# A change to a kernel

A Trainium2 kernel in raw Bass. Each change is traced through the code before it is run; then its result is given, and at the end why.

## The inputs

From the reference program:

~~~python
kernel_name = 'mk_xattn_ffn_d1_seqx_r4_ca4cc9'
~~~

The reference program's inputs, by name, type and shape:

~~~text
x: float32 [2, 512, 256]
ctx_1024: float32 [2, 1024, 256]
L0_xattn_W_Q: float32 [256, 256]
L0_xattn_b_Q: float32 [256]
L0_xattn_W_K: float32 [256, 256]
L0_xattn_b_K: float32 [256]
L0_xattn_W_V: float32 [256, 256]
L0_xattn_b_V: float32 [256]
L0_xattn_W_O: float32 [256, 256]
L0_xattn_b_O: float32 [256]
L0_ffn_router_w: float32 [8, 256]
L0_ffn_router_bias: float32 [8]
L0_ffn_sw1: float32 [256, 512]
L0_ffn_sw3: float32 [256, 512]
L0_ffn_sw2: float32 [512, 256]
L0_ffn_ew1: float32 [8, 256, 256]
L0_ffn_ew2: float32 [8, 256, 256]
~~~

## The kernel

This version passes the check below. Parts that the changes do not touch are left out, as marked.

~~~python
from contextlib import ExitStack
import concourse.bass as bass
from concourse import mybir
F32 = mybir.dt.float32
F32R = mybir.dt.float32r
BF16 = mybir.dt.bfloat16
ALU = mybir.AluOpType
ACT = mybir.ActivationFunctionType
AX = mybir.AxisListType
P = 128
B, S, T, D = 2, 512, 1024, 256
NH, DK = 16, 16
NE, HS = 8, 512
N = 512
KT = D // P
GH = 4
NG = B * NH // GH
HG = NH // GH
QT = S // P
KP = T // P // 2
UG = GH * KP
NU = NG * UG
H_LEAD = 6
LEAD = 22
TERMS = 6
KROWS = TERMS * DK
EPS = 1e-5
BF16_ONES = 1.0 + 2.0 ** -9 - 2.0 ** -16
SLOTS = 3
PR = 8
HR = 7
EW = 6
def xattn_ffn(nc, x, ctxT, wqT, wkT, wvT, woP, smalls, bias_rows, sw1, sw3, sw2, ew1, ew2, out):
    splits = [("w", 0), ("c", 0, 0), ("c", 0, 1), ("w", 1), ("w", 2), ("c", 1, 0), ("c", 1, 1)]
    jobs = [("T", 0, 0, 0), ("T", 0, 1, 0), ("K", 0, 0, 0), ("K", 0, 0, 1), ("Q", 0, 0, 0),
            ("K", 0, 1, 0), ("K", 0, 1, 1), ("Q", 0, 1, 0)] + [("V", 0, i, 0) for i in range(4)]
    jobs += [("T", 1, 0, 0), ("T", 1, 1, 0)]
    for m in range(2):
        jobs += [("K", 1, m, 0), ("K", 1, m, 1), ("Q", 1, m, 0)]
    jobs += [("B", 0, 0, 0)] + [("V", 1, i, 0) for i in range(4)]
    NJ = len(jobs)
    LAST_KQ = jobs.index(("Q", 1, 1, 0))
    POOL_MID = 9
    kq_jobs = [j for j in jobs if j[0] in "KQ"]
    kq_of = {j: c for c, j in enumerate(kq_jobs)}
    def job_frees(i, upto):
        return sum(1 for n in range(upto) if n % 4 == i)
    def around_unit(n):
        todo = []
        m = n + LEAD
        if m < NU:
            todo += [("max", m)]
        if n % 2 == 1 and n >= 5:
            q = n // 4 - 1
            if q < NU // 4:
                todo += [("pv", q, (n % 4) // 2)]
        if n % UG == 11 and n // UG + 1 < NG:
            todo += [("negmax", n // UG + 1)]
        g, r = n // UG - 1, n % UG
        if 0 <= g < NG:
            if r == 3:
                todo += [("evac", g)]
            if r == 5:
                todo += [("recip", g)]
            if g < NG - 1:
                if r == 9:
                    todo += [("sums", g)]
                if r == 10:
                    todo += [("norm", g)]
                if r == 14 and g % HG == HG - 1:
                    todo += [("oproj_part", g // HG), ("oproj", g // HG)]
        i = n - NU + H_LEAD
        if 0 <= i < H_LEAD:
            todo += [("h_part", i // 4, i % 4 // KT, i % KT)]
        r = n - 6 * UG
        if 1 <= r <= 4:
            todo += [("stats2", 0, r - 1)]
        if r == 5:
            todo += [("var2", 0)]
        if r == 6:
            todo += [("rstd2", 0)]
        if r == 11:
            todo += [("norm2", 0)]
        if r == 14:
            todo += [("xpose2", 0)]
        if 16 <= r <= 19:
            todo += [("logits", 0, r - 16)]
        if r == 22:
            todo += [("router", 0)]
        return todo
    steps = [("stats", 0), ("split", 0), ("rstd", 0), ("split", 1), ("norm1", 0), ("split", 2), ("split", 3)]
    steps += [("job", 0), ("job", 1), ("job", 2), ("mid", 0), ("mid", 1), ("split", 4), ("job", 3), ("mid", 2), ("job", 4)]
    steps += [("mid", 3), ("mid", 4), ("stats", 1), ("job", 5), ("rstd", 1), ("job", 6), ("mid", 5)]
    steps += [("norm1", 1), ("ones", 0), ("job", 7), ("split", 5), ("mid", 6), ("split", 6), ("mid", 7), ("ones", 1)]
    m = 0
    for n in range(8, NJ):
        steps.append(("job", n))
        if n == 13:
            steps.append(("wo",))
        for _ in range(min(2 if n >= 10 else 0, UG - m)):
            steps.append(("max", m))
            m += 1
        if n > 8 and n != LAST_KQ + 1:
            steps.append(("mid", n - 1))
        if n == LAST_KQ:
            steps += [("mid", n)] + [("max", i) for i in range(m, UG)] + [("negmax", 0)]
            m = UG
        if n > LAST_KQ:
            steps.append(("max", m))
            m += 1
    steps += [("mid", NJ - 1), ("clear",), ("ones", 2)] + [("max", i) for i in range(m, LEAD)]
    for n in range(NU + 6):
        if n < NU:
            steps.append(("unit", n))
        steps += around_unit(n)
    pairs = [(tb, k) for tb in range(2) for k in range(4 + NE)]
    steps += [("h_part", i // 4, i % 4 // KT, i % KT) for i in range(H_LEAD, 14)]
    steps += [("h", 0), ("h", 1), ("sums", NG - 1), ("norm", NG - 1)]
    steps += [("oproj_part", 1)] + [("h_part", 3, 1, kt) for kt in range(KT)]
    steps += [("h", 2), ("h", 3), ("oproj", 1)]
    for p in range(4, len(pairs)):
        tb, k = pairs[p]
        if p == 6:
            steps += [("stats2", 1, t) for t in range(4)]
        if p == 7:
            steps += [("var2", 1), ("rstd2", 1)]
        if p == 8:
            steps += [("norm2", 1)]
        steps.append(("h", p))
        if p == 10:
            steps += [("xpose2", 1)]
        if p in (13, 14, 15):
            steps += [("logits", 1, p - 13)]
        if p == 15:
            steps += [("logits", 1, 3), ("router", 1)]
# ... lines 136 to 141 left out
    steps.append(("y", 2 * (NE + 1) - 1))
    ring_at = {}
    for st in steps:
        if st[0] in ("max", "negmax", "sums", "oproj_part", "xpose2", "y"):
            ring_at[st] = len(ring_at)
        if st[0] == "logits" and st[2] == 0:
            ring_at[("router", st[1])] = len(ring_at)
        if st[0] == "oproj_part":
            ring_at[("oproj", st[1])] = ring_at.pop(st)
        if st[0] == "h_part" and st[1] < 2 and st[2:] == (0, 0):
            ring_at[("h", st[1])] = len(ring_at)
    def y_of_entry(i):
        tb, k = i // (4 + 2 * NE), i % (4 + 2 * NE)
        return tb * (NE + 1) + (0 if k < 4 else 1 + (k - 4) // 2)
    def entry_of_pair(p):
        tb, k = pairs[p]
        return tb * (4 + 2 * NE) + (k if k < 4 else 4 + 2 * (k - 4))
    NSW = 6
    NCH = NSW + 2 * 2 * NE
    sw_src = [sw1[0:P, :], sw1[P:D, :], sw3[0:P, :], sw3[P:D, :],
              sw2[0:2 * P, :].rearrange("(k p) n -> p k n", p=P), sw2[2 * P:, :].rearrange("(k p) n -> p k n", p=P)]
    EARLY = NSW + EW
    def chunk_src(c):
        if c < NSW:
            return sw_src[c]
        q = (c - NSW) // 2 % NE
        return (ew1, ew2)[(c - NSW) % 2][q].rearrange("(k p) n -> p k n", p=P)
    with ExitStack() as ctx:
        def sb(name, shape, dt):
            return ctx.enter_context(nc.sbuf_tensor(name, shape, dt))
        def sem(name):
            return ctx.enter_context(nc.semaphore(name))
        psum = ctx.enter_context(nc.psum_tensor("psum", [P, 8, N], F32))
        bank = [psum[:, i, :] for i in range(8)]
        acc = bank[3]
        x_sb = sb("x_sb", [P, 8, D], F32)
        R1 = sb("R1", [P, 8, 1024], F32R)
        SWH = sb("SWH", [P, NSW, 1024], F32R)
        WH = sb("WH", [P, 10, N], F32R)
        XT = sb("XT", [P, 8, N], F32R)
        PB = sb("PB", [P, PR, 2 * N], F32)
        VA = sb("VA", [P, B, 8, NH, DK + 1], F32)
        QS = [sb(f"QS{i}", [P, GH, S], BF16) for i in range(SLOTS)]
        KS = [sb(f"KS{i}", [P, GH, T], BF16) for i in range(SLOTS)]
        RAW = sb("RAW", [P, 2, N], F32)
        TMP = sb("TMP", [P, 4, N], F32)
        PARTS = sb("PARTS", [P, 2, 3, N], BF16)
        parts = [PARTS[:, 0], PARTS[:, 1],
                 RAW[:, :, :].bitcast(BF16).rearrange("p a b -> p (a b)")[:, 0:3 * N].rearrange("p (i n) -> p i n", i=3)]
        small = sb("small", [P, 4 + HG + KT * NE], F32)
        bqk, bv_sb = small[:, 0:4], small[:, 4:4 + HG]
        rw_raw = small[:, 4 + HG:].rearrange("p (k e) -> p k e", k=KT)
        rows = sb("rows", [P, D + NE], F32)
        bo_sb, rb_sb = rows[:, 0:D], rows[:, D:]
        rw = sb("rw", [P, 2, KT, NE], F32R)
        ident = sb("ident", [P, P], F32)
        identb = sb("identb", [P, P], BF16)
        sel = sb("sel", [P, P], F32)
        stats = sb("stats", [P, 8, 6], F32)
        mv = sb("mv", [P, 8, 2], F32)
        ve = sb("ve", [P, 8], F32)
# ... lines 203 to 205 left out
        nt2 = sb("nt2", [P, 8], F32)
        rstd = sb("rstd", [P, 8], F32)
        negm = sb("negm", [P, 2, GH, QT], F32)
        nhl = sb("nhl", [P, 2, QT, 2, GH], BF16)
# ... lines 210 to 216 left out
        wraw = PB[:, 4:6, :].rearrange("p a b -> p (a b)").rearrange("p (w k n) -> p w k n", w=4, k=KT)
        woraw = PB[:, 6, :].rearrange("p (g n) -> p g n", g=HG)
        R1f = R1[:, :, :].rearrange("p a b -> p (a b)")
        ctx_hl = [R1f[:, i * 4096:(i + 1) * 4096].rearrange("p (k t) -> p k t", k=KT) for i in range(2)]
        w_hl = [[WH[:, 2 * w + i, :].rearrange("p (k n) -> p k n", k=KT) for i in range(2)] for w in range(3)]
        WK, WQ, WV = 0, 1, 2
        wo_hl = [WH[:, 6 + 2 * i:8 + 2 * i, :].rearrange("p a b -> p (a b)").rearrange("p (g n) -> p g n", g=HG)
                 for i in range(2)]
        xt_hl = [XT[:, 4 * i:4 * i + 4, :].rearrange("p (k b) n -> p k b n", b=2) for i in range(2)]
        U, RC, RU = TMP[:, 0, :], TMP[:, 1, :], TMP[:, 3, :]
        ao = [[WH[:, 2 * i + u, :] for u in range(2)] for i in range(3)] + [[XT[:, 1, :], XT[:, 3, :]]]
        hid = [[R1[:, 6 + i, u * N:(u + 1) * N] for u in range(2)] for i in range(2)]
        hid += [[WH[:, 2 * i + u, :] for u in range(2)] for i in range(5)]
        nrow = RU[0:2 * GH, :].bitcast(BF16).rearrange("p (b n) -> p b n", b=2)
        rt = QS[2][:, :, :].bitcast(F32).rearrange("p a b -> p (a b)")[:, 0:12 * 8 * NE]\
            .rearrange("p (i t e) -> p i t e", i=12, e=NE)
        qs_d = nc.dram_tensor("qs_d", (B, 2, 3, 2, DK, GH, S), BF16, kind="Internal").ap()
        ks_d = nc.dram_tensor("ks_d", (B, 2, 3, 2, DK, GH, T), BF16, kind="Internal").ap()
# ... lines 235 to 239 left out
        ld_rows = sem("ld_rows")
        consts = sem("consts")
        const_step = sem("const_step")
        ones = sem("ones")
# ... lines 244 to 263 left out
        ring_full = sem("ring_full")
        ring_empty = sem("ring_empty")
        negm_ready = sem("negm_ready")
        scores_done = sem("scores_done")
        exp_done = sem("exp_done")
        pv_done = sem("pv_done")
        u_ready = sem("u_ready")
        a_hi = sem("a_hi")
        a_lo = sem("a_lo")
        bo_added = sem("bo_added")
# ... lines 274 to 279 left out
        ru_loaded = sem("ru_loaded")
        ru_zero = sem("ru_zero")
        rt_exp = sem("rt_exp")
        h_full = sem("h_full")
# ... lines 284 to 288 left out
        def ring_bank(st, i=0):
            return bank[4 + 2 * (ring_at[st] % 2) + i]
        def h_bank(p, i):
            return ring_bank(("h", p), i) if p < 2 else bank[2 * (p % 2) + i]
        def kq_count(b, m):
            return 3 * (2 * b + m)
        @block.sync
        def _(sp):
# ... lines 297 to 329 left out
            def load_bias(g):
                sp.wait_ge(ring_empty, ring_at[("negmax", g)] + 1)
                for c in range(2):
                    sp.dma_start(QS[g % SLOTS][KROWS + c:KROWS + c + 1, :, :],
                                 nrow[GH * c:GH * c + GH, g % 2, :]).then_inc(bias_loaded[g % 2], 16)
            def load_chunk(c):
                if c == 0:
                    sp.wait_ge(kq_stored[11], 16)
                if c >= 2:
                    sp.wait_ge(w_split, c - 1)
                dst = RAW[:, c % 2, :]
                if c >= 4:
                    dst = dst.rearrange("p (k n) -> p k n", k=2)
                sp.dma_start(dst, chunk_src(c)).then_inc(wraw_loaded[c % 2], 16)
# ... lines 344 to 355 left out
            for g in range(NG):
                if g + 1 < NG:
                    load_bias(g + 1)
                if g + SLOTS < NG:
                    load_stack(g + SLOTS)
                sp.wait_ge(u_ready, g + 1)
                sp.dma_start(sums16[:, :], U[DK::32, :]).then_inc(su_loaded, 16)
                sp.wait_ge(su_recip, g + 1)
                sp.dma_start(RU[DK::32, :], rsum16[:, :]).then_inc(ru_loaded, 16)
                for c in range(2 * g, min(2 * g + 2, EARLY)):
                    load_chunk(c)
            for c in range(EARLY, NCH):
                load_chunk(c)
            for tb in range(2):
                sp.wait_ge(ring_empty, ring_at[("y", (tb + 1) * (NE + 1) - 1)] + 1)
                sp.dma_start(out.rearrange("(t p) d -> p t d", p=P)[:, 4 * tb:4 * tb + 4, :],
                             x_sb[:, 4 * tb:4 * tb + 4, :]).then_inc(stored, 16)
            sp.wait_ge(stored, 32)
        @block.gpsimd
        def _(pool):
            k = 0
            for t in (ident, identb, sel):
                pool.memset(t[:, :], 0.0).then_inc(const_step, 1)
            pool.wait_ge(const_step, 3)
            for t in (ident, identb):
                pool.affine_select(out=t[:, :], in_=t[:, :], compare_op=ALU.not_equal, fill=1.0, base=0,
                                   pattern=[[-1, P]], channel_multiplier=1).then_inc(consts, 1)
            sv = sel[:, :].rearrange("p (a i) -> p a i", a=4)
            pool.affine_select(out=sv, in_=sv, compare_op=ALU.not_equal, fill=1.0, base=-DK,
                               pattern=[[-32, 4], [0, 32]], channel_multiplier=1).then_inc(consts, 1)
            pool.memset(RU, 0.0).then_inc(ru_zero, 1)
            pool.memset(VA[:, :, :, :, DK:DK + 1], 1.0).then_inc(consts, 1)
            for e in range(NE):
                pool.memset(desc[:, e:e + 1], float(NE - e)).then_inc(consts, 1)
            thirds = 0
            for st in steps:
                if st[0] == "split" and splits[st[1]][0] == "c":
                    _, b, tb = splits[st[1]]
                    c0 = b * T + tb * N
# ... lines 395 to 397 left out
                    lows = 2 * b + tb + 1
                elif st[0] == "mid" and jobs[st[1]][0] in "KQ":
                    n = st[1]
                    c = kq_of[jobs[n]]
                    if c >= POOL_MID:
                        pool.wait_ge(kq_hi, c + 1)
                        pool.wait_ge(job_free[n % 4], n // 4 + 1)
                        pool.tensor_tensor(TMP[:, c % 3, :], TMP[:, c % 3, :], parts[c % 3][:, 0, :], ALU.subtract)\
                            .then_inc(kq_rest, 1)
                        pool.wait_ge(kq_rest, c - POOL_MID + 1)
                        pool.tensor_scalar(parts[c % 3][:, 1, :], TMP[:, c % 3, :], 1.0, 1.0, ALU.mult, ALU.mult)\
                            .then_inc(kq_mid, 1)
# ... lines 410 to 413 left out
                elif st[0] == "ones":
                    pool.wait_ge(consts, 3 + 1 + NE)
                    pool.wait_ge(kq_split, thirds)
                    pool.wait_ge(ctx_lo, lows)
# ... lines 418 to 435 left out
            def split_chunk(c):
# ... lines 437 to 439 left out
                else:
# ... lines 441 to 444 left out
                    if c >= EARLY:
                        q = (c - EARLY) // 2
                        pool.wait_ge(ring_full, ring_at[("y", q // NE * (NE + 1) + 1 + q % NE)] + 1)
                pool.tensor_scalar(hi, RAW[:, c % 2, :], 1.0, 1.0, ALU.mult, ALU.mult).then_inc(pool_chain, 1)
                pool.wait_ge(pool_chain, 3 + c)
                pool.tensor_tensor(lo, RAW[:, c % 2, :], raw(hi), ALU.subtract).then_inc(w_split, 1)
            for g in range(NG):
                for c in range(2 * g, min(2 * g + 2, EARLY)):
                    split_chunk(c)
                pool.wait_ge(a_hi, g + 1)
                pool.tensor_tensor(ao[g % HG][1], RC, raw(ao[g % HG][0]), ALU.subtract).then_inc(a_lo, 1)
            for c in range(EARLY, NCH):
                split_chunk(c)
        @block.scalar
        def _(act):
            def deviation(n, ts):
                act.wait_ge(var_ready, n)
                act.activation(std[:, ts], ve[:, ts], ACT.Sqrt).then_inc(std_ready, 1)
            def split_high(i):
                it = splits[i]
                if it[0] == "w":
                    act.wait_ge(ld_w[it[1]], 16)
                    act.activation(w_hl[it[1]][0], wraw[:, it[1]], ACT.Copy).then_inc(split_hi, 1)
                else:
                    act.wait_ge(ld_ctx[it[2] if it[1] == 0 else 2], 16)
                    c0 = it[1] * T + it[2] * N
                    act.activation(ctx_hl[0][:, :, c0:c0 + N], craw[:, :, c0:c0 + N], ACT.Copy).then_inc(split_hi, 1)
            def job(n):
                kind, b, m, tb = jobs[n]
                if kind == "T":
                    act.wait_ge(jobs_done, n + 1)
                    act.activation(xt_hl[0][:, m, b, :], bank[n % 4][:, :], ACT.Copy).then_inc(xt_hi, 1)
                if kind == "V":
                    act.wait_ge(jobs_done, n + 1)
                    act.activation(VA[:, b, 2 * m:2 * m + 2, :, 0:DK],
                                   bank[n % 4].rearrange("p (t h d) -> p t h d", t=2, h=NH), ACT.Copy)\
                       .then_inc(job_free[n % 4], 1)
                if kind in "KQ":
                    c = kq_of[jobs[n]]
                    act.wait_ge(jobs_done, n + 1)
                    if c == 0:
                        act.wait_ge(ld_small, 16)
                    if c >= 3:
                        act.wait_ge(kq_split, c - 2)
                        act.wait_ge(kq_stored[c - 3], 16)
                    bias = bqk[:, m:m + 1] if kind == "Q" else bqk[:, 2 + m:3 + m]
                    act.activation(TMP[:, c % 3, :], bank[n % 4][:, :], ACT.Identity, bias=bias).then_inc(kq_hi, 1)
                    act.activation(parts[c % 3][:, 0, :], bank[n % 4][:, :], ACT.Identity, bias=bias)\
                        .then_inc(job_free[n % 4], 1)
            def unit(n):
                if n >= PR:
                    act.wait_ge(pv_done, 2 * (n // 4) - 2)
                elif n == 0:
                    act.wait_ge(pool_split, 2)
                    act.wait_ge(w_lo, 3)
                    act.wait_ge(ctx_lo, 4)
                for i in range(2):
                    act.wait_ge(scores_done, 2 * n + i + 1)
                    act.activation(PB[:, n % PR, i * N:(i + 1) * N], bank[(2 * n + i) % 3], ACT.Exp,
                                   scale=DK ** -0.5).then_inc(exp_done, 1)
            def hidden(p):
                tb, k = pairs[p]
                if p < 2:
                    act.wait_ge(ring_full, ring_at[("h", p)] + 1)
                else:
                    act.wait_ge(h_full, p - 1)
                if p == 0:
                    act.wait_ge(pv_done, 2 * (NU // 4 - 1))
                for i in range(1 if k < 4 else 2):
                    e = entry_of_pair(p) + i
                    if e >= 4:
                        act.wait_ge(ht_ready, e - 3)
                    act.activation(PB[:, e % 4, N:], h_bank(p, i), ACT.Silu if k < 4 else ACT.Gelu)\
                       .then_inc(g_ready, 1)
            for st in steps:
                if st[0] == "split":
                    split_high(st[1])
                elif st[0] == "job":
                    job(st[1])
                elif st[0] in ("rstd", "rstd2"):
                    deviation(st[1] + (1 if st[0] == "rstd" else 3), slice(4 * st[1], 4 * st[1] + 4))
                elif st[0] == "unit":
                    unit(st[1])
                elif st[0] == "evac":
                    g = st[1]
                    act.wait_ge(pv_done, 2 * (g + 1) * KP)
                    if g:
                        act.wait_ge(ring_empty, ring_at[("sums", g - 1)] + 1)
                    else:
                        act.wait_ge(kq_split, len(kq_jobs))
                        act.wait_ge(acc_zero, 1)
                    act.activation(U, acc, ACT.Copy).then_inc(u_ready, 1)
                elif st[0] == "norm":
                    g = st[1]
                    act.wait_ge(ring_empty, ring_at[("sums", g)] + 1)
                    if g == 0:
                        act.wait_ge(jobs_done, NJ)
                    if g == HG:
                        act.wait_ge(ring_full, ring_at[("oproj", 0)] + 1)
                    act.activation(ao[g % HG][0], RC, ACT.Copy).then_inc(a_hi, 1)
                elif st[0] == "xpose2":
                    b = st[1]
                    act.wait_ge(ring_full, ring_at[st] + 1)
                    for i in range(2):
                        act.activation(xt_hl[0][:, i, b, :], ring_bank(st, i), ACT.Copy).then_inc(t2_hi, 1)
                elif st[0] == "router":
                    b = st[1]
                    act.wait_ge(rt_logits, b + 1)
                    act.activation(rt[:, 1, 4 * b:4 * b + 4], rt[:, 0, 4 * b:4 * b + 4], ACT.Exp, scale=-1.0)\
                       .then_inc(rt_exp, 1)
                elif st[0] == "h":
                    hidden(st[1])
        @block.vector
        def _(dve):
            chain = [0]
            def link(ins):
                chain[0] += 1
                ins.then_inc(dve_chain, 1)
                dve.wait_ge(dve_chain, chain[0])
            def variances(b):
                ts = slice(4 * b, 4 * b + 4)
                for t in range(4 * b, 4 * b + 4):
                    last = dve.bn_aggr(mv[:, t, :], stats[:, t, :])
                link(last)
                dve.tensor_scalar(ve[:, ts], mv[:, ts, 1], EPS, None, ALU.add).then_inc(var_ready, 1)
            def refine_rstd(n, ts):
                dve.wait_ge(std_ready, n)
                link(dve.reciprocal(rstd0[:, ts], std[:, ts]))
                link(dve.tensor_tensor(nt1[:, ts], rstd0[:, ts], rstd0[:, ts], ALU.mult))
                link(dve.tensor_tensor(nt2[:, ts], nt1[:, ts], ve[:, ts], ALU.mult))
                link(dve.tensor_scalar(nt1[:, ts], nt2[:, ts], -0.5, 1.5, ALU.mult, ALU.add))
                link(dve.tensor_tensor(rstd[:, ts], rstd0[:, ts], nt1[:, ts], ALU.mult))
            def normalise(t):
                dve.tensor_scalar(xn[:, t, :], x_sb[:, t, :], mv[:, t, 0:1], rstd[:, t:t + 1],
                                  ALU.subtract, ALU.mult).then_inc(xn_ready, 1)
            def split_low(i):
                it = splits[i]
                if it[0] == "w":
                    dve.wait_ge(split_hi, i + 1)
                    dve.tensor_tensor(w_hl[it[1]][1], wraw[:, it[1]], raw(w_hl[it[1]][0]), ALU.subtract)\
                        .then_inc(w_lo, 1)
            def job(n):
                kind, b, m, tb = jobs[n]
                if kind == "T":
                    i = 2 * b + m
                    dve.wait_ge(xt_hi, i + 1)
                    dve.tensor_tensor(xt_hl[1][:, m, b, :], bank[n % 4][:, :], raw(xt_hl[0][:, m, b, :]), ALU.subtract)\
                        .then_inc(job_free[n % 4], 1)
                if kind in "KQ" and kq_of[jobs[n]] < POOL_MID:
                    c = kq_of[jobs[n]]
                    dve.wait_ge(kq_hi, c + 1)
                    dve.wait_ge(job_free[n % 4], n // 4 + 1)
                    link(dve.tensor_tensor(TMP[:, c % 3, :], TMP[:, c % 3, :], parts[c % 3][:, 0, :], ALU.subtract))
                    dve.tensor_copy(parts[c % 3][:, 1, :], TMP[:, c % 3, :]).then_inc(kq_mid, 1)
                if kind == "B":
                    dve.wait_ge(jobs_done, n + 1)
                    dve.wait_ge(ld_rows, 16)
                    dve.tensor_tensor(bo_sb[:, :], bank[n % 4][:, 0:D], bo_sb[:, :], ALU.add)\
                       .then_inc(job_free[n % 4], 1)
            def route(st):
# ... lines 605 to 608 left out
                if b == 0:
                    dve.wait_ge(consts, 12)
                    dve.wait_ge(ld_rows, 16)
                ring_wait(st)
# ... lines 613 to 615 left out
                dve.wait_ge(rt_logits, b + 1)
                dve.tensor_copy(rs[:, 0, 0:1], lg[:, 0, 0:1]).then_inc(ring_empty, 1)
                dve.wait_ge(rt_exp, b + 1)
                bc = lambda v: v.broadcast_to([P, 4, NE])
# ... lines 620 to 625 left out
                def first_max(oh):
                    link(dve.tensor_reduce(col(0), sel_, AX.X, ALU.max))
                    link(dve.tensor_tensor(eq, sel_, bc(col(0)), ALU.is_equal))
                    link(dve.tensor_tensor(w_, eq, bc(dsv), ALU.mult))
                    link(dve.tensor_reduce(col(1), w_, AX.X, ALU.max))
                    link(dve.tensor_tensor(oh, w_, bc(col(1)), ALU.is_equal))
# ... lines 632 to 645 left out
            def hidden(p):
                tb, k = pairs[p]
                for i in range(1 if k < 4 else 2):
# ... lines 649 to 652 left out
                    if k < 4:
                        freed = ring_empty if p < 2 else h_free[p % 2]
                        dve.tensor_tensor(gt, gt, h_bank(p, 1), ALU.mult).then_inc(freed, 1)
                        dve.wait_ge(freed, ring_at[("h", p)] + 1 if p < 2 else shared_before(pairs, p))
                    if e >= HR:
                        dve.wait_ge(ring_full, ring_at[("y", y_of_entry(e - HR))] + 1)
                    elif e == 2:
                        dve.wait_ge(ring_full, ring_at[("oproj", 1)] + 1)
                    link(dve.tensor_copy(hi, gt))
                    dve.tensor_tensor(lo, gt, raw(hi), ALU.subtract).then_inc(ht_ready, 1)
            def add_y(y):
                tb, k = y // (NE + 1), y % (NE + 1)
                ring_wait(("y", y))
                for t in range(4):
# ... lines 667 to 670 left out
                    else:
                        last = dve.scalar_tensor_tensor(out=dst, in0=src, scalar=comb[:, 4 * tb + t, k - 1:k],
                                                        in1=dst, op0=ALU.mult, op1=ALU.add)
                last.then_inc(ring_empty, 1)
                dve.wait_ge(ring_empty, ring_at[("y", y)] + 1)
            def ring_wait(st):
                dve.wait_ge(ring_full, ring_at[st] + 1)
            def maxima(m):
                g, r = m // UG, m % UG
                ring_wait(("max", m))
                k0 = 4 + 2 * (ring_at[("max", m)] % 2)
                dve.tensor_reduce(negm[:, g % 2, r // QT, r % QT:r % QT + 1],
                                  psum[:, k0:k0 + 2, :].rearrange("p a n -> p (a n)"), AX.X, ALU.max, negate=True)\
                   .then_inc(ring_empty, 1)
                if r == UG - 1:
                    dve.wait_ge(ring_empty, ring_at[("max", m)] + 1)
                    nv = negm[:, g % 2].rearrange("p j q -> p q j")
                    link(dve.tensor_copy(nhl[:, g % 2, :, 0, :], nv))
                    dve.tensor_tensor(nhl[:, g % 2, :, 1, :], nv, nhl[:, g % 2, :, 0, :], ALU.subtract)\
                       .then_inc(negm_ready, 1)
            def xt_low(i, b, src):
                dve.wait_ge(t2_hi, 2 * b + i + 1)
                return dve.tensor_tensor(xt_hl[1][:, i, b, :], src, raw(xt_hl[0][:, i, b, :]), ALU.subtract)
            for st in steps:
                if st[0] == "mid":
                    job(st[1])
                elif st[0] == "clear":
                    dve.wait_ge(job_free[3], job_frees(3, NJ))
                    dve.memset(acc, 0.0).then_inc(acc_zero, 1)
                elif st[0] == "split":
                    split_low(st[1])
                elif st[0] == "stats":
                    dve.wait_ge(ld_x[st[1]], 16)
                    for t in range(4 * st[1], 4 * st[1] + 4):
                        last = dve.bn_stats(stats[:, t, :], x_sb[:, t, :])
                    link(last)
                    variances(st[1])
                elif st[0] == "norm1":
                    refine_rstd(1 + st[1], slice(4 * st[1], 4 * st[1] + 4))
                    for t in range(4 * st[1], 4 * st[1] + 4):
                        normalise(t)
                elif st[0] == "stats2":
                    b, t = st[1:]
                    dve.wait_ge(ring_empty, ring_at[("oproj", b)] + 1)
                    link(dve.bn_stats(stats[:, 4 * b + t, :], x_sb[:, 4 * b + t, :]))
                elif st[0] == "var2":
                    variances(st[1])
                elif st[0] == "norm2":
                    b = st[1]
                    if b == 0:
                        dve.wait_ge(scores_done, 2 * 6 * UG)
                    refine_rstd(3 + b, slice(4 * b, 4 * b + 4))
                    for t in range(4 * b, 4 * b + 4):
                        normalise(t)
                elif st[0] == "xpose2":
                    b = st[1]
                    ring_wait(st)
                    xt_low(0, b, ring_bank(st, 0))
                    xt_low(1, b, ring_bank(st, 1)).then_inc(ring_empty, 1)
                elif st[0] == "router":
                    route(st)
                elif st[0] == "max":
                    maxima(st[1])
                elif st[0] == "negmax":
                    g = st[1]
                    ring_wait(st)
                    src = ring_bank(st)
                    if g == 0:
                        dve.wait_ge(ru_zero, 1)
                    if g >= 2:
                        dve.wait_ge(bias_loaded[g % 2], 32 * (g // 2))
                    dve.tensor_copy(nrow[:, g % 2, :], src[0:2 * GH, :]).then_inc(ring_empty, 1)
                elif st[0] == "sums":
                    g = st[1]
                    ring_wait(st)
                    src = ring_bank(st)
                    if g:
                        dve.wait_ge(a_lo, g)
                    dve.tensor_tensor(RC, src[:, :], U, ALU.mult).then_inc(ring_empty, 1)
                elif st[0] == "recip":
                    dve.wait_ge(su_loaded, 16 * (st[1] + 1))
                    if st[1]:
                        dve.wait_ge(ru_loaded, 16 * st[1])
                    dve.reciprocal(rsum16[:, :], sums16[:, :]).then_inc(su_recip, 1)
                elif st[0] == "oproj":
                    b = st[1]
                    dve.wait_ge(bo_added, 8)
                    ring_wait(st)
                    for i in range(2):
                        t = 4 * b + 2 * i
                        dst = x_sb[:, t:t + 2, :]
                        last = dve.tensor_tensor(dst, ring_bank(st, i).rearrange("p (t n) -> p t n", t=2), dst, ALU.add)
                    last.then_inc(ring_empty, 1)
                elif st[0] == "h":
                    hidden(st[1])
                elif st[0] == "y":
                    add_y(st[1])
        @block.tensor
        def _(pe):
            def product(dst, a_hl, b_hl, first=True, last=True):
                for i, (u, v) in enumerate(((0, 0), (0, 1), (1, 0))):
                    r = pe.matmul(dst, a_hl[u], b_hl[v], start=first and i == 0, stop=last and i == 2)
                return r
            def job(n):
                kind, b, m, tb = jobs[n]
                o = bank[n % 4]
                if n >= 4:
                    pe.wait_ge(job_free[n % 4], n // 4)
                if kind == "B":
                    pe.wait_ge(ld_small, 16)
                    pe.wait_ge(ld_wo, 16)
                    for hg in range(HG):
                        r = pe.matmul(o[:, 0:D], bv_sb[:, hg:hg + 1].broadcast_to([P, P]), woraw[:, hg, :],
                                      start=(hg == 0), stop=(hg == HG - 1))
                elif kind == "T":
                    pe.wait_ge(xn_ready, 4 * b + 4)
                    pe.wait_ge(consts, 2)
                    for t in range(4):
                        r = pe.transpose(o[:, t * P:(t + 1) * P], xn[:, 4 * b + t, m * P:(m + 1) * P], ident[:, :])
                elif kind == "K":
                    pe.wait_ge(w_lo, 1)
                    pe.wait_ge(ctx_lo, 2 * b + tb + 1)
                    c0 = b * T + tb * N
                    for kt in range(KT):
                        r = product(o[:, :], [w[:, kt, m * P:(m + 1) * P] for w in w_hl[WK]],
                                    [c[:, kt, c0:c0 + N] for c in ctx_hl], kt == 0, kt == KT - 1)
                elif kind == "Q":
                    pe.wait_ge(w_lo, 2)
                    for kt in range(KT):
                        t = jobs.index(("T", b, kt, 0))
                        pe.wait_ge(job_free[t % 4], t // 4 + 1)
                    for kt in range(KT):
                        r = product(o[:, :], [w[:, kt, m * P:(m + 1) * P] for w in w_hl[WQ]],
                                    [t[:, kt, b, :] for t in xt_hl], kt == 0, kt == KT - 1)
                else:
                    pe.wait_ge(w_lo, 3)
                    pe.wait_ge(ctx_lo, 2 * b + (1 if m < 2 else 2))
                    for t in range(2):
                        c0 = b * T + (2 * m + t) * P
                        for kt in range(KT):
                            r = product(o[:, t * D:(t + 1) * D], [c[:, kt, c0:c0 + P] for c in ctx_hl],
                                        [w[:, kt, :] for w in w_hl[WV]], kt == 0, kt == KT - 1)
                r.then_inc(jobs_done, 1)
            def hidden_part(p, i, kt):
                tb, k = pairs[p]
                if k < 4:
                    w, c0 = SWH[:, 2 * i + kt, :], k * P
                else:
                    w, c0 = R1[:, (2 * (tb * NE + k - 4)) % EW, :], kt * D + i * P
                return product(h_bank(p, i), [w[:, u * N + c0:u * N + c0 + P] for u in range(2)],
                               [v[:, kt, tb, :] for v in xt_hl], kt == 0, kt == KT - 1)
            def ring_wait(st):
                if ring_at[st] >= 2:
                    pe.wait_ge(ring_empty, ring_at[st] - 1)
            for st in steps:
                if st[0] == "job":
                    job(st[1])
                elif st[0] == "unit":
                    n = st[1]
                    g, r = n // UG, n % UG
                    kp, j = r // GH, r % GH
                    s = g % SLOTS
                    if r == 0:
                        pe.wait_ge(bias_loaded[g % 2], 32 * (g // 2 + 1))
                        if g < SLOTS:
                            pe.wait_ge(ones, g + 1)
                        pe.wait_ge(stk_loaded[s], 96 * (g // SLOTS + 1))
                    for i in range(2):
                        t = 2 * n + i
                        if t < 3:
                            pe.wait_ge(job_free[t], job_frees(t, NJ))
                        else:
                            pe.wait_ge(exp_done, t - 2)
                        k0 = (2 * kp + i) * P
                        pe.matmul(bank[t % 3], KS[s][0:KROWS + 2, j, k0:k0 + P], QS[s][0:KROWS + 2, j, :],
                                  start=True, stop=True).then_inc(scores_done, 1)
                elif st[0] == "max":
                    m = st[1]
                    g, r = m // UG, m % UG
                    s, j, qt = g % SLOTS, r // QT, r % QT
                    if r == 0:
                        pe.wait_ge(stk_loaded[s], 96 * (g // SLOTS + 1))
                    ring_wait(st)
                    for half in range(2):
                        last = pe.matmul(ring_bank(st, half), QS[s][0:KROWS, j, qt * P:(qt + 1) * P],
                                         KS[s][0:KROWS, j, half * N:(half + 1) * N], start=True, stop=True)
                    last.then_inc(ring_full, 1)
                elif st[0] == "negmax":
                    g = st[1]
                    ring_wait(st)
                    o = ring_bank(st)
                    pe.wait_ge(negm_ready, g + 1)
                    for qt in range(QT):
                        last = pe.matmul(o[0:2 * GH, qt * P:(qt + 1) * P],
                                         nhl[:, g % 2, qt].rearrange("p c j -> p (c j)"), identb[:, :],
                                         start=True, stop=True)
                    last.then_inc(ring_full, 1)
                elif st[0] == "pv":
                    q, kk = st[1:]
                    g, kp = q // KP, q % KP
                    if kk == 0:
                        pe.wait_ge(exp_done, 2 * (4 * q + 4))
                        if kp == 0:
                            if g:
                                pe.wait_ge(u_ready, g)
                            else:
                                pe.wait_ge(acc_zero, 1)
                    b, hg = g // HG, g % HG
                    for j in range(GH):
                        last = pe.matmul(acc[32 * j:32 * j + DK + 1, :], VA[:, b, 2 * kp + kk, GH * hg + j, :],
                                         PB[:, (4 * q + j) % PR, kk * N:(kk + 1) * N],
                                         start=(kp == 0 and kk == 0), stop=(kp == KP - 1 and kk == 1))
                    last.then_inc(pv_done, 1)
                elif st[0] == "sums":
                    g = st[1]
                    ring_wait(st)
                    o = ring_bank(st)
                    pe.wait_ge(ru_loaded, 16 * (g + 1))
                    pe.matmul(o[:, :], sel[:, :], RU, start=True, stop=True).then_inc(ring_full, 1)
                elif st[0] in ("oproj_part", "oproj"):
                    b = st[1]
                    if st[0] == "oproj_part":
                        groups = range(HG - 1)
                        pe.wait_ge(pool_split, 2)
                        ring_wait(("oproj", b))
                    else:
                        groups = range(HG - 1, HG)
                    pe.wait_ge(a_lo, HG * b + groups[-1] + 1)
                    for i in range(2):
                        o = ring_bank(("oproj", b), i)
                        for t in range(2):
                            t0 = (2 * i + t) * P
                            for hg in groups:
                                last = product(o[:, t * D:(t + 1) * D], [a[:, t0:t0 + P] for a in ao[hg]],
                                               [w[:, hg, :] for w in wo_hl],
                                               t == 0 and hg == 0, t == 1 and hg == HG - 1)
                    if st[0] == "oproj":
                        last.then_inc(ring_full, 1)
# ... lines 909 to 917 left out
                elif st[0] == "logits":
                    b, t = st[1:]
                    if t == 0:
                        pe.wait_ge(ring_empty, ring_at[("xpose2", b)] + 1)
                        ring_wait(("router", b))
                    o = ring_bank(("router", b))
# ... lines 924 to 928 left out
                elif st[0] == "h":
                    p = st[1]
                    tb, k = pairs[p]
                    if p < 4:
                        continue
                    if tb and k == 0:
                        pe.wait_ge(ring_empty, ring_at[("xpose2", 1)] + 1)
                    if pairs[p - 2][1] < 4:
                        pe.wait_ge(h_free[p % 2], shared_before(pairs, p - 2))
# ... lines 938 to 946 left out
                elif st[0] == "h_part":
                    p, i, kt = st[1:]
                    if (i, kt) == (0, 0):
# ... lines 950 to 954 left out
                        else:
                            pe.wait_ge(u_ready, NG)
                    last = hidden_part(p, i, kt)
                    if (i, kt) == (1, 1):
# ... lines 959 to 976 left out
def raw(ap):
    return ap.bitcast(F32)
def shared_before(pairs, p):
    return sum(1 for i in range(2, p + 1) if i % 2 == p % 2 and pairs[i][1] < 4)
_OUTS = [((1024, 256), 'float32')]
def kernel(**inputs):
# ... lines 983 to 988 left out
    def by_d(v):
        return v.reshape(-1, HG, GH, DK).transpose(0, 1, 3, 2).reshape(v.shape)
    def padded(v):
        rows = v.reshape(HG, GH, DK, -1).transpose(1, 2, 0, 3)
        out = _np.zeros((GH, 32, HG, v.shape[-1]), v.dtype)
        out[:, :DK] = rows
        return out.reshape(P, HG, -1)
    data = {
        "x": a["x"].reshape(B * S, D),
# ... lines 998 to 1009 left out
    for name, v in data.items():
        v = _np.ascontiguousarray(v)
        arrays[f"in_{name}_dram"] = v
        args.append(nc.dram_tensor(f"in_{name}_dram", v.shape, _mybir.dt.from_np(v.dtype), kind="ExternalInput").ap())
    args.append(nc.dram_tensor("out_0_dram", (B * S, D), F32, kind="ExternalOutput").ap())
# ... lines 1015 to 1018 left out
~~~

## The check

Each version is built for the chip and then run in the instruction-level simulator with its race detector on. The run must end, and the outputs must be finite and agree with the reference within bounds. A version can fail by a data race, a semaphore race, a deadlock, NaN or inf, wrong values, a read of memory that it has not written, or a refusal by the build. The simulator fills memory that was never written with NaN and refuses most reads of bytes that still belong to an earlier tile. The race detector takes semaphore waits and drains, with what follows from them, as order. Queue order serves between TensorE's matmuls and transposes, except in the row-tile case below; on another engine it does not order a compute instruction's write after an earlier compute instruction's read, whatever the distance. It also counts as data races, when nothing orders them, two engines on one PSUM bank and 32-partition quadrant, reads included; two matmuls from different row tiles of one tiling mode into one bank and quadrant; and two Pool instructions in which different Q7 cores both read or both write the same 16 partitions, the cores being counted from each operand's start partition. A wait on an engine's compute instruction covers its earlier compute instructions. Most reads of SBUF or PSUM bytes last written under another tensor's name are refused, padding included.

## Change 1, to the kernel above

~~~diff
--- before.py
+++ after.py
@@ -20,7 +20,7 @@
 KP = T // P // 2
 UG = GH * KP
 NU = NG * UG
-H_LEAD = 6
+H_LEAD = 8
 LEAD = 22
 TERMS = 6
 KROWS = TERMS * DK
~~~

### Trace

1. The diff has one hunk: `H_LEAD = 6` becomes 8. It moves the `h_part` steps in `around_unit` (`i = n - NU + H_LEAD`) and shortens the trailing list `range(H_LEAD, 14)`. Through `ring_at` it touches the numbering of ring entries, and with it banks 4 to 7, `ring_full` and `ring_empty`. No shape or allocation changes.

2. Constants: NG = 2*16/4 = 8, KP = 4, UG = 16, NU = 128, HG = 4, KT = 2. Before, i = 0..5 fell on n = 122..127 and the tail issued 6..13. After, i = 0..7 falls on n = 120..127 and the tail issues 8..13. Every (p, i, kt) of i = 0..13 is still issued once, in order, so no half product is lost or repeated.

3. Which ring entries lie near n = 120? `max` ends at n = 105 and `negmax` at n = 107. `xpose2` 0 is at n = 110, and the entry of `router` 0 is made by `logits` at n = 112. `sums` 6 comes at n = 121 (g = 6, r = 9), before that trip's `h_part`. Entries before n = 120 are 128 `max`, 8 `negmax`, 6 `sums`, 1 `oproj`, 1 `xpose2` and 1 `router`, which makes 145, numbered 0..144.

4. Old numbering: `sums` 6 = 145, `h` 0 = 146 (n = 122), `h` 1 = 147 (n = 126). New numbering: `h` 0 = 145 (n = 120, `h_part` (0,0,0)), `sums` 6 = 146 (n = 121), `h` 1 = 147 (n = 124). `h` 0 now takes banks 6 and 7, `sums` 6 bank 4, and `h` 1 banks 6 and 7 again.

5. Does the order of release match the numbering? DVE alone increments `ring_empty` in the printed lines, one per entry. In `steps`, DVE meets `sums` 6 at n = 121, while `("h", 0)` stands after the whole unit loop. The releases therefore go up to 144 (count 145), then `sums` 6 (count 146), and only later `h` 0. The numbering has `h` 0 first, so the count and the entry numbers disagree.

6. PE side at n = 121: `ring_wait` for entry 146 asks `ring_empty` >= 145, met once `router` 0 is released. The matmul then raises `ring_full` to 146, because `h` 0 is not yet complete. DVE's `ring_wait` for `sums` 6 asks 147. That needs the completion of `h` 0 at its (1,1) part, n = 123; the increment itself is in left-out lines. Can PE get there? Unit 123 has t = 246 and 247, needing `exp_done` >= 244 and 245. ACT finishes unit 122 (count 246) before its next step. The `pv` of n = 123 has kk = 1 and no exp wait. PE can reach it, so DVE's `sums` 6 can run and brings `ring_empty` to 146. This wait closes.

7. ACT at n = 122 meets `norm` 6: `act.wait_ge(ring_empty, ring_at[("sums", g)] + 1)`, which is now 147. In the old numbering it was 146, exactly the count after `sums` 6. Now one more release is needed. Who gives it?

8. After `sums` 6, DVE's next steps through n = 133 are examined. There is no `max` or `negmax` left. `recip` 7 falls at n = 133 (g = 7, r = 5) and waits `su_loaded` >= 128. SP issues that eighth load after `sp.wait_ge(u_ready, g + 1)` = 8. `u_ready` 8 comes from ACT's `evac` 7 at n = 131, which stands behind `norm` 6 on ACT. The next `ring_empty` increment, in `hidden(0)`, lies behind `recip` 7. The cycle is ACT `norm` 6 -> DVE `hidden(0)` -> DVE `recip` 7 -> SP load -> ACT `evac` 7 -> ACT `norm` 6.

9. Does PE's stream offer an escape? Unit 124 has t = 249, which needs `exp_done` >= 247. ACT's unit 123 is behind the blocked `norm`, so PE stops as well. Pool waits for `a_hi` 7 from the same `norm`. All five queues halt.

10. Is there an earlier bank race? `h` 1 in banks 6 and 7 would ask `ring_empty` >= 146, which `sums` 6 satisfies although `h` 0 still holds those banks. That part follows unit 124 on PE, which never issues its second matmul, so this overwrite is not reached. `h` 0 at n = 120 takes banks 6 and 7 after entry 143; the printed part of its wait is incomplete (lines 950 to 954 are left out), and with the usual `ring_wait` it asks 144, releasing entry 143. `sums` 6 in bank 4 is closed by its wait for 145. No earlier fault is found.

11. Ranking: the bank reuse by `h` 1 is a latent fault behind the stop. The wait for 147 against a reachable count of 146 holds on every schedule. If even `h` 0's completion were missing, DVE would stop at `sums` 6 instead, with the same kind of end. The forecast is a deadlock near unit 122 to 124.

Verdict before the run: it deadlocks (chance of passing: 2 in 100).

### Result

The version deadlocked.

~~~text
DeadlockException: Deadlock detected!
simulate(): machine quiescent with 10 timeline(s) still parked — deadlock:
  Core 0: ACT waits for DVE, DVE waits for SP, SP waits for ACT.
  Core 0: ACT is stuck at I-1355 (Activation, kernel.py:544): ring_empty (Sem152) is 146 and must be >= 147. DVE I-2069 (TensorTensor, kernel.py:655) would add 1, but comes 2 instructions after I-2066, where DVE is stuck; 23 more instructions would add to it.
  Core 0: DVE is stuck at I-2066 (EventSemaphore, just before kernel.py:754): su_loaded (Sem166) is 112 and must be >= 128. SP I-241 (DMACopy, kernel.py:362) would add 16, but SP is stuck at it.
  Core 0: SP is stuck at I-241 (DMACopy, kernel.py:362): u_ready (Sem157) is 7 and must be >= 8. ACT I-1383 (Activation, kernel.py:536) would add 1, but comes 17 instructions after I-1355, where ACT is stuck.
  Core 0: PL is stuck at I-469 (TensorTensor, kernel.py:455): a_hi (Sem158) is 6 and must be >= 7. ACT I-1355 (Activation, kernel.py:544) would add 1, but ACT is stuck at it; 1 more instruction would add to it.
  Core 0: PE is stuck at I-4108 (Matmult, kernel.py:845): exp_done (Sem155) is 246 and must be >= 247. ACT I-1358 (Activation, kernel.py:503) would add 
~~~

## Trying a fix

Steps 4, 5, 7 and 8 found this fault. ACT's `norm` 6 wants `ring_empty` 147 because `("h", 0)` took 145 before `sums` 6; DVE has given 146. `h` 0 must be numbered after `sums` 6, as DVE releases it and PE completes it.

~~~diff
--- before.py
+++ after.py
@@ -149,5 +149,5 @@
         if st[0] == "oproj_part":
             ring_at[("oproj", st[1])] = ring_at.pop(st)
-        if st[0] == "h_part" and st[1] < 2 and st[2:] == (0, 0):
+        if st[0] == "h_part" and st[1] < 2 and st[2:] == (0, 1):
             ring_at[("h", st[1])] = len(ring_at)
     def y_of_entry(i):
~~~

Part (0, 1) of `h` 0 falls at n = 121, after `sums` 6, so `sums` 6, `h` 0 and `h` 1 get 145, 146 and 147 again. With the likely `ring_wait`, part (0, 0) waits for 145, which router 0 supplies independently of PE's later work. `ring_full` rises in that order, and `norm` 6 asks 146. The remaining risk is that the left-out waits before `hidden_part` do not cover operands read two units earlier; this seems small. Chance of passing: 93 in 100.

The patched version passed the check.

The run confirms that numbering `h` 0 after `sums` 6 cures the deadlock with `H_LEAD = 8` kept; the patched version was not run on a chip. The forecast guessed the left-out `ring_wait`. If it stands there, part (0, 0) now waits for router 0's release as well. Starting `h_part` at n = 121, behind `sums` 6, would also restore the order, but gives up one trip of lead (not run).

## Why change 1 failed

The deciding rule comes from the code: a count stands for a ring number only when releases follow the numbering. Before the change, the first part of `h` 0 came after `sums` 6, so step order and release order agreed, although nothing in `ring_at` enforced it. A chip would hang too: these are program waits that nothing can satisfy, which the Trainium skill's page on debugging hangs names as a usual cause.

The trace in hindsight. The forecast was right. Step 7 decided it and step 8 closed the cycle; the message also confirms step 9's stop of PE and of Pool. Step 6 relied on a left-out `ring_full` increment for `h` 0; DVE having got past `sums` 6 to its stop at `recip` 7 settles that. Step 10 guessed `h` 0's left-out wait, and its reuse of banks 6 and 7 by `h` 1 was never reached. In the patched version that reuse is absent: `h` 0 is entry 146 in banks 4 and 5, `h` 1 is entry 147 in banks 6 and 7.

To carry over. When producer steps are moved, earlier or later, in a ring whose entries are numbered by step order, compare the new numbering with the order in which the consumer engine releases entries, and recount every wait of the form `ring_at[...] + 1`, including those on third engines.
